# A change to a kernel

A Trainium2 kernel in Tile for eight cores. Each change is traced through the code before it is run; then its result is given, and at the end why.

## The inputs

From the reference program:

~~~python
kernel_name = 'mk_recurrent_d1_jaxref_r4_177763'
_drawn_inputs = setup_float32
def setup_float32(seed: int=0):
    np.random.seed(seed)
    _w = jnp.asarray
    def _L0_attn_setup():
        import jax, jax.numpy as jnp
        import numpy as np
        D_INNER = 512
        D_STATE = 16
        DT_RANK = 128
        BATCH = 2
        SEQLEN = 512
        key = jax.random.key(0)
        ks = jax.random.split(key, 5)
        x = jax.random.normal(ks[0], (BATCH, SEQLEN, D_INNER), dtype=jnp.float32)
        x_proj_w = jax.random.normal(ks[1], (DT_RANK + 2 * D_STATE, D_INNER), dtype=jnp.float32) * (1.0 / np.sqrt(D_INNER))
        dt_proj_w = jax.random.normal(ks[2], (D_INNER, DT_RANK), dtype=jnp.float32) * (1.0 / np.sqrt(DT_RANK))
        dt_proj_b = jax.random.normal(ks[3], (D_INNER,), dtype=jnp.float32) * 0.1
        a_init = jnp.broadcast_to(jnp.arange(1, D_STATE + 1, dtype=jnp.float32)[None, :], (D_INNER, D_STATE))
        A_log = jnp.log(a_init)
        D_param = jnp.ones((D_INNER,), dtype=jnp.float32)
        return {'x': x, 'x_proj_w': x_proj_w, 'dt_proj_w': dt_proj_w, 'dt_proj_b': dt_proj_b, 'A_log': A_log, 'D_param': D_param}
    _L0_attn_in = _L0_attn_setup()
    def _L0_ffn_setup():
        import jax, jax.numpy as jnp
        import numpy as np
        N, S, D = (8, 512, 512)
        O = 512
        E = 8
        K = 2
        key = jax.random.key(0)
        ks = jax.random.split(key, 5)
        scale_in = 1.0 / np.sqrt(D)
        x = jax.random.normal(ks[0], (N, S, D), dtype=jnp.float32)
        gate_w = jax.random.uniform(ks[1], (D, E), dtype=jnp.float32, minval=-scale_in, maxval=scale_in)
        gate_b = jax.random.uniform(ks[2], (E,), dtype=jnp.float32, minval=-scale_in, maxval=scale_in)
        expert_w = jax.random.uniform(ks[3], (E, D, O), dtype=jnp.float32, minval=-scale_in, maxval=scale_in)
        expert_b = jax.random.uniform(ks[4], (E, O), dtype=jnp.float32, minval=-scale_in, maxval=scale_in)
        return {'x': x, 'gate_w': gate_w, 'gate_b': gate_b, 'expert_w': expert_w, 'expert_b': expert_b}
    _L0_ffn_in = _L0_ffn_setup()
    _d = {'L0_attn_x': _L0_attn_in['x'], 'L0_attn_x_proj_w': _L0_attn_in['x_proj_w'], 'L0_attn_dt_proj_w': _L0_attn_in['dt_proj_w'], 'L0_attn_dt_proj_b': _L0_attn_in['dt_proj_b'], 'L0_attn_A_log': _L0_attn_in['A_log'], 'L0_attn_D_param': _L0_attn_in['D_param'], 'L0_ffn_gate_w': _L0_ffn_in['gate_w'], 'L0_ffn_gate_b': _L0_ffn_in['gate_b'], 'L0_ffn_expert_w': _L0_ffn_in['expert_w'], 'L0_ffn_expert_b': _L0_ffn_in['expert_b']}
    _x0 = _d['L0_attn_x']
    _d['L0_attn_x'] = jax.random.normal(jax.random.fold_in(jax.random.key(0), 1), (16, 512, 512), dtype=_x0.dtype)
    del _x0
    return _d
def setup_float32(seed=0):
    import zlib
    import numpy as np
    out = dict(_drawn_inputs(seed))
    spreads = {'L0_attn_D_param': (1.0, 0.2)}
    factors = {}
    for name, (base, spread) in spreads.items():
        noise = np.random.default_rng([zlib.crc32(name.encode()), seed]).standard_normal(out[name].shape)
        drawn = base * np.exp(spread * noise) if base else spread * noise
        out[name] = jnp.asarray(drawn.astype(out[name].dtype))
    for name, factor in factors.items():
        out[name] = (out[name] * factor).astype(out[name].dtype)
    return out
def setup_inputs():
    return {k: jnp.asarray(v).astype(jnp.bfloat16) for k, v in setup_float32(0).items()}
~~~

## The kernel

This version passes the check below.

~~~python
from concourse import mybir, bass
from concourse.masks import make_identity
dt = mybir.dt
ALU = mybir.AluOpType
AF = mybir.ActivationFunctionType
AX = mybir.AxisListType
BF = dt.bfloat16
F32 = dt.float32
EPS = 1e-5
NT = 23
def input_shard_spec():
    return {"L0_attn_x": (("core_a", "core_b", "hbm"), None, None)}
def kernel(tc, ins, outs):
    nc = tc.nc
    x = ins["L0_attn_x"]
    out = outs[0]
    groups = [list(range(8))]
    cm = tc.tile_pool(name="cst", bufs=1)
    cst = cm.__enter__()
    cw = tc.tile_pool(name="wrk", bufs=3)
    wrk = cw.__enter__()
    ce_ = tc.tile_pool(name="early", bufs=1)
    early = ce_.__enter__()
    cp = tc.tile_pool(name="ps", bufs=1, space=bass.MemoryType.PSUM)
    ps = cp.__enter__()
    cd = tc.tile_pool(name="dram", bufs=1, space=bass.MemoryType.DRAM)
    dram = cd.__enter__()
    UNITS = [(0, 1, 0, 2), (1, 1, 0, 2), (2, 2, 0, 1), (2, 2, 1, 1)]
    PW = [2048, 1024, 1024]
    every = [dram.tile([8, 128, w], BF, name=f"every{i}") for i, w in enumerate(PW)]
    ccm = tc.collective(replica_groups=groups, shared_outs=[e[:] for e in every], sems=3)
    cc = ccm.__enter__()
    xs = early.tile([128, 8, 512], BF, name="xs")
    xv = x.rearrange("b (kt p par) d -> par b p kt d", par=2, p=128)
    wxp = early.tile([128, 512], BF, name="wxp")
    wxb = early.tile([32, 512], BF, name="wxb")
    wdt = early.tile([128, 4, 128], BF, name="wdt")
    alog = early.tile([128, 4, 16], BF, name="alog")
    bdt_row = early.tile([1, 512], BF, name="bdt_row")
    dpar_row = early.tile([1, 512], BF, name="dpar_row")
    gw = early.tile([128, 4, 8], BF, name="gw")
    gb_row = early.tile([1, 8], BF, name="gb_row")
    nc.sync.dma_start(out=xs[:, 0:2, :], in_=xv[0, 0])
    nc.scalar.dma_start(out=xs[:, 2:4, :], in_=xv[0, 1])
    nc.sync.dma_start(out=xs[:, 4:6, :], in_=xv[1, 0])
    nc.scalar.dma_start(out=xs[:, 6:8, :], in_=xv[1, 1])
    nc.sync.dma_start(out=gw[:], in_=ins["L0_ffn_gate_w"].rearrange("(c p) e -> p c e", p=128))
    nc.scalar.dma_start(out=wxp[:], in_=ins["L0_attn_x_proj_w"][0:128, :])
    nc.sync.dma_start(out=wxb[:], in_=ins["L0_attn_x_proj_w"][128:160, :])
    nc.scalar.dma_start(out=wdt[:], in_=ins["L0_attn_dt_proj_w"].rearrange("(c p) r -> p c r", p=128))
    nc.sync.dma_start(out=bdt_row[:], in_=ins["L0_attn_dt_proj_b"][:].unsqueeze(0))
    nc.sync.dma_start(out=gb_row[:], in_=ins["L0_ffn_gate_b"][:].unsqueeze(0))
    nc.scalar.dma_start(out=alog[:], in_=ins["L0_attn_A_log"].rearrange("(c p) n -> p c n", p=128))
    nc.sync.dma_start(out=dpar_row[:], in_=ins["L0_attn_D_param"][:].unsqueeze(0))
    ident = cst.tile([128, 128], BF, name="ident")
    make_identity(nc, ident[:])
    ones = cst.tile([128, 128], BF, name="ones")
    nc.vector.memset(ones[:], 1.0)
    mhalf = cst.tile([128, 8], F32, name="mhalf")
    nc.vector.memset(mhalf[:], -0.5)
    zeros = early.tile([128, 512], BF, name="zeros")
    nc.vector.memset(zeros[:], 0.0)
    xsl = dram.tile([NT * 128, 512], BF, name="xsl")
    ysl = dram.tile([NT * 128, 512], BF, name="ysl")
    nc.sync.dma_start(out=xsl[:].rearrange("(i p) d -> p i d", p=128), in_=zeros[:].unsqueeze(1).broadcast_to([128, NT, 512]))
    dcat = cst.tile([128, 4, 3, 512], BF, name="dcat")
    nc.vector.memset(dcat[:, :, 2, :].rearrange("p c (b k) -> p c b k", b=2)[:, :, :, 0:1], 1e30)
    duo = cst.tile([128, 4, 2, 258], BF, name="duo")
    nc.vector.memset(duo[:, :, :, 0:1], 0.0)
    tri = early.tile([128, 128], BF, name="tri")
    nc.gpsimd.affine_select(out=tri[:], in_=ones[:], compare_op=ALU.is_gt, fill=0.0, base=0, pattern=[[1, 128]], channel_multiplier=-1)
    iota8 = early.tile([128, 8], F32, name="iota8")
    nc.gpsimd.iota(iota8[:], pattern=[[1, 8]], base=0, channel_multiplier=0, allow_small_or_imprecise_dtypes=True)
    iotaT = early.tile([128, NT], F32, name="iotaT")
    nc.gpsimd.iota(iotaT[:], pattern=[[1, NT]], base=0, channel_multiplier=0, allow_small_or_imprecise_dtypes=True)
    iotaP = early.tile([128, 1], F32, name="iotaP")
    nc.gpsimd.iota(iotaP[:], pattern=[[0, 1]], base=0, channel_multiplier=1, allow_small_or_imprecise_dtypes=True)
    ms = tc.manual_schedule()
    ms.__enter__()
    am = cst.tile([128, 4, 16], F32, name="am")
    pg = ps.tile([128, 8, 8], F32, name="pg", tag="y", bufs=1)
    xTs = {}
    def gate_tr(t, eng):
        pt = ps.tile([128, 4, 128], BF, name="ptx", tag="m", bufs=3)
        for c in range(4):
            nc.tensor.transpose(pt[:, c, :], xs[:, t, c * 128:(c + 1) * 128], ident[:])
        xT = early.tile([128, 4, 128], BF, name="xT", bufs=3)
        eng(xT[:], pt[:])
        xTs[t] = xT
    def gate_mm(t):
        for c in range(4):
            nc.tensor.matmul(pg[:, t, :], xTs[t][:, c, :], gw[:, c, :], start=(t == 0 and c == 0), stop=(t == 7 and c == 3))
    wxpT = early.tile([128, 4, 160], BF, name="wxpT")
    wdtT = early.tile([128, 512], BF, name="wdtT")
    gate_tr(0, nc.scalar.copy)
    gate_tr(1, nc.scalar.copy)
    gate_mm(0)
    gate_tr(2, nc.scalar.copy)
    gate_mm(1)
    pt = ps.tile([128, 4, 160], BF, name="ptw", tag="m", bufs=3)
    for c in range(4):
        nc.tensor.transpose(pt[:, c, 0:128], wxp[:, c * 128:(c + 1) * 128], ident[:])
        nc.tensor.transpose(pt[:, c, 128:160], wxb[:, c * 128:(c + 1) * 128], ident[0:32, 0:32])
    nc.scalar.copy(wxpT[:], pt[:])
    nc.scalar.activation(am[:], alog[:], AF.Exp)
    gate_mm(2)
    pt = ps.tile([128, 512], BF, name="ptd", tag="m", bufs=3)
    for c in range(4):
        nc.tensor.transpose(pt[:, c * 128:(c + 1) * 128], wdt[:, c, :], ident[:])
    nc.scalar.copy(wdtT[:], pt[:])
    mv = early.tile([128, 8, 2], F32, name="mv")
    rstd = early.tile([128, 8], F32, name="rstd")
    nmr = early.tile([128, 8], F32, name="nmr")
    xn = cst.tile([128, 8, 512], BF, name="xn")
    def stats(t):
        st = early.tile([128, 6], F32, name="st", bufs=2)
        nc.vector.bn_stats(st[:], xs[:, t, :])
        nc.vector.bn_aggr(mv[:, t, :], st[:])
    def stat_a(h0):
        sl = slice(h0, h0 + 4)
        nc.vector.tensor_scalar(rstd[:, sl], mv[:, sl, 1], EPS, None, ALU.add)
        nc.gpsimd.tensor_tensor(rstd[:, sl], rstd[:, sl], mhalf[:, sl], ALU.pow)
    def stat_b(h0):
        sl = slice(h0, h0 + 4)
        nc.vector.scalar_tensor_tensor(nmr[:, sl], mv[:, sl, 0], -1.0, rstd[:, sl], ALU.mult, ALU.mult)
    def norm(t):
        nc.vector.tensor_scalar(xn[:, t, :], xs[:, t, :], rstd[:, t:t + 1], nmr[:, t:t + 1], ALU.mult, ALU.add)
    for t in range(4):
        stats(t)
    stat_a(0)
    stats(4)
    stats(5)
    stat_b(0)
    for t in range(4):
        norm(t)
    stats(6)
    stats(7)
    stat_a(4)
    xnT = cst.tile([128, 4, 1024], BF, name="xnT")
    dtT = early.tile([128, 1024], BF, name="dtT")
    bcT = early.tile([32, 1024], BF, name="bcT")
    scr = dram.tile([32, 1024], BF, name="scr")
    def xn_tr(t, eng):
        pt = ps.tile([128, 4, 128], BF, name="ptx", tag="m", bufs=3)
        for c in range(4):
            nc.tensor.transpose(pt[:, c, :], xn[:, t, c * 128:(c + 1) * 128], ident[:])
        eng(xnT[:, :, t * 128:(t + 1) * 128], pt[:])
    def proj_dt(par, eng):
        sl = slice(par * 512, par * 512 + 512)
        pm = ps.tile([128, 512], F32, name="pdt", tag="u", bufs=3)
        for c in range(4):
            nc.tensor.matmul(pm[:], wxpT[:, c, 0:128], xnT[:, c, sl], start=(c == 0), stop=(c == 3))
        eng(dtT[:, sl], pm[:])
    def proj_bc(par, eng):
        sl = slice(par * 512, par * 512 + 512)
        pm = ps.tile([128, 512], F32, name="pbc", tag="u", bufs=3)
        for c in range(4):
            nc.tensor.matmul(pm[0:32, :], wxpT[:, c, 128:160], xnT[:, c, sl], start=(c == 0), stop=(c == 3))
        eng(bcT[:, sl], pm[0:32, :])
        nc.sync.dma_start(out=scr[:, sl], in_=bcT[:, sl])
    for t in range(4):
        xn_tr(t, nc.scalar.copy)
    gate_tr(3, nc.scalar.copy)
    stat_b(4)
    for t in range(4, 8):
        norm(t)
    proj_bc(0, nc.vector.tensor_copy)
    for t in range(4, 8):
        xn_tr(t, nc.scalar.copy if t % 2 == 0 else nc.vector.tensor_copy)
    proj_bc(1, nc.vector.tensor_copy)
    proj_dt(0, nc.vector.tensor_copy)
    proj_dt(1, nc.vector.tensor_copy)
    be = cst.tile([128, 16, 512], BF, name="be")
    ce = cst.tile([128, 16, 512], BF, name="ce")
    co = cst.tile([128, 16, 512], BF, name="co")
    for q in range(4):
        nsl = slice(q * 4, q * 4 + 4)
        nc.sync.dma_start(out=be[:, nsl, :], in_=scr[q * 4:q * 4 + 4, 511:1023].partition_broadcast(128))
        nc.sync.dma_start(out=co[:, nsl, :], in_=scr[16 + q * 4:20 + q * 4, 512:1024].partition_broadcast(128))
        nc.sync.dma_start(out=ce[:, nsl, :], in_=scr[16 + q * 4:20 + q * 4, 0:512].partition_broadcast(128))
    pc = ps.tile([128, 512], F32, name="pcol", tag="m", bufs=3)
    for c in range(4):
        nc.tensor.matmul(pc[:, c:c + 1], bdt_row[0:1, c * 128:(c + 1) * 128], ones[0:1, 0:1], start=(c == 0), stop=False)
    for c in range(4):
        nc.tensor.matmul(pc[:, 4 + c:5 + c], dpar_row[0:1, c * 128:(c + 1) * 128], ones[0:1, 0:1], start=False, stop=False)
    for c in range(4):
        nc.tensor.matmul(pc[:, 8:16], ones[:], gw[:, c, :], start=False, stop=False)
    nc.tensor.matmul(pc[:, 16:24], ones[0:1, :], gb_row[:], start=False, stop=True)
    cols = cst.tile([128, 24], F32, name="cols")
    nc.vector.tensor_copy(cols[:], pc[:, 0:24])
    nc.vector.tensor_scalar(am[:], am[:], -1.0, None, ALU.mult)
    softs = []
    for c in range(4):
        for par in range(2):
            pm = ps.tile([128, 512], F32, name="pdl", tag="u", bufs=3)
            nc.tensor.matmul(pm[:], wdtT[:, c * 128:(c + 1) * 128], dtT[:, par * 512:par * 512 + 512], start=True, stop=True)
            softs.append(nc.scalar.activation(dcat[:, c, par, :], pm[:], AF.Softplus, bias=cols[:, c:c + 1]))
            if c == 0 and par == 0:
                pb = ps.tile([128, 8, 32], BF, name="pbct", tag="m", bufs=3)
                for t in range(8):
                    nc.tensor.transpose(pb[:, t, :], bcT[:, t * 128:(t + 1) * 128], ident[0:32, 0:32])
                bct = cst.tile([128, 8, 32], F32, name="bct")
                nc.vector.tensor_copy(bct[:], pb[:])
    dut = cst.tile([128, 8, 512], BF, name="dut")
    k2 = lambda ap: ap.rearrange("p (b k) -> p b k", b=2)
    def prep(c, eng):
        nc.vector.tensor_tensor(k2(dcat[:, c, 2, :])[:, :, 1:256], k2(dcat[:, c, 0, :])[:, :, 1:256],
                                k2(dcat[:, c, 1, :])[:, :, 0:255], ALU.add)
        due = wrk.tile([128, 512], BF, name="due", bufs=1)
        eng.tensor_tensor(due[:], dcat[:, c, 0, :], xnT[:, c, 0:512], ALU.mult)
        nc.vector.tensor_tensor(duo[:, c, :, 1:257], k2(dcat[:, c, 1, :]), k2(xnT[:, c, 512:1024]), ALU.mult)
        pt = ps.tile([128, 4, 128], BF, name="ptu", tag="m", bufs=3)
        for k in range(4):
            nc.tensor.transpose(pt[:, k, :], due[:, k * 128:(k + 1) * 128], ident[:])
        nc.vector.tensor_copy(dut[:, 0:4, c * 128:(c + 1) * 128], pt[:])
    def prep_odd(c):
        pt = ps.tile([128, 4, 128], BF, name="ptu", tag="m", bufs=3)
        for k in range(4):
            nc.tensor.transpose(pt[:, k, :], duo[:, c, k // 2, 1 + (k % 2) * 128:129 + (k % 2) * 128], ident[:])
        nc.scalar.copy(dut[:, 4:8, c * 128:(c + 1) * 128], pt[:])
    diagB = cst.tile([128, 4, 16, 128], BF, name="diagB")
    def mk_diag(q, split):
        for j in range(2):
            for k in range(4):
                n = q * 2 + j
                if split and j == 1:
                    nc.scalar.activation(diagB[:, k, n, :], ident[:], AF.Copy, scale=bct[:, k, n:n + 1])
                else:
                    nc.vector.tensor_scalar(diagB[:, k, n, :], ident[:], bct[:, k, n:n + 1], None, ALU.mult)
    diagD = cst.tile([128, 4, 128], BF, name="diagD")
    diagS = cst.tile([128, 4, 128], BF, name="diagS")
    GRP = [(u, q) for u in range(4) for q in range(8)]
    NG = len(GRP)
    st8 = [dict() for _ in range(NG)]
    yt = {}
    def blk(u, i):
        c0, ncn, b0, nb = UNITS[u]
        if ncn == 1:
            return i, c0, i
        return b0 * 2 + i % 2, c0 + i // 2, (i % 2) * 2 + i // 2
    def bc4(u, a, nsl):
        c0, ncn, b0, nb = UNITS[u]
        v = a[:, nsl, :].rearrange("p n (b k) -> p n b k", b=2)
        if ncn == 2:
            v = v[:, :, b0:b0 + 1, :].broadcast_to([128, 2, 2, 256])
        return v
    f4 = lambda ap: ap.rearrange("p n (b k) -> p n b k", b=2)
    def exps(i, dep=None):
        u, q = GRP[i]
        c0, ncn, b0, nb = UNITS[u]
        E = wrk.tile([128, 3, 2, 512], BF, name="E")
        st8[i]["E"] = E
        for j in range(2):
            n = q * 2 + j
            if ncn == 1:
                ii = [nc.scalar.activation(E[:, :, j, :], dcat[:, c0, :, :], AF.Exp, scale=am[:, c0, n:n + 1])]
            else:
                ii = [nc.scalar.activation(E[:, :, j, s * 256:(s + 1) * 256], dcat[:, c0 + s, :, b0 * 256:(b0 + 1) * 256],
                                           AF.Exp, scale=am[:, c0 + s, n:n + 1]) for s in range(2)]
            if dep is not None:
                for a in ii:
                    for s in dep:
                        tc.add_manual_dep(a.ins, s.ins.name, mybir.DependencyInfo(mybir.DependencyClass.NoSync, mybir.DependencyReason.DATA), reason="one table set")
    def mulG(i):
        u, q = GRP[i]
        G = wrk.tile([128, 2, 512], BF, name="G")
        st8[i]["G"] = G
        nc.gpsimd.tensor_tensor(f4(G[:]), bc4(u, co, slice(q * 2, q * 2 + 2)), f4(st8[i]["E"][:, 1]), ALU.mult)
    def mulT(i):
        u, q = GRP[i]
        c0, ncn, b0, nb = UNITS[u]
        t1 = wrk.tile([128, 2, 512], BF, name="t1", bufs=2)
        st8[i]["t1"] = t1
        if ncn == 1:
            du = duo[:, c0, :, 0:256]
        else:
            du = duo[:, c0:c0 + 2, b0, 0:256]
        nc.vector.tensor_tensor(f4(t1[:]), bc4(u, be, slice(q * 2, q * 2 + 2)), du.unsqueeze(1).broadcast_to([128, 2, 2, 256]), ALU.mult)
        nc.vector.tensor_tensor(t1[:], t1[:], st8[i]["E"][:, 0], ALU.mult)
    def udiag(i):
        u, q = GRP[i]
        st8[i]["u"] = []
        for j in range(2):
            up = ps.tile([128, 512], F32, name="u", tag="u", bufs=3)
            st8[i]["u"].append(up)
            for m in range(4):
                k, c, _ = blk(u, m)
                nc.tensor.matmul(up[:, m * 128:(m + 1) * 128], dut[:, k, c * 128:(c + 1) * 128], diagB[:, k, q * 2 + j, :],
                                 start=(m == 0), stop=False)
    def uident(i):
        for j in range(2):
            nc.tensor.matmul(st8[i]["u"][j][:], ident[:], st8[i]["t1"][:, j, :], start=False, stop=True)
    def scans(i):
        h = wrk.tile([128, 2, 512], BF, name="h")
        st8[i]["h"] = h
        for j in range(2):
            nc.vector.tensor_tensor_scan(h[:, j, :], st8[i]["E"][:, 2, j, :], st8[i]["u"][j][:], 0.0, ALU.mult, ALU.add)
    def mulPe(i):
        nc.vector.tensor_tensor(st8[i]["G"][:], st8[i]["G"][:], st8[i]["h"][:], ALU.mult)
    def mulPo(i):
        u, q = GRP[i]
        po = wrk.tile([128, 2, 512], BF, name="po")
        st8[i]["po"] = po
        eng = nc.vector if i in DVE_PO else nc.gpsimd
        eng.tensor_tensor(f4(po[:]), bc4(u, ce, slice(q * 2, q * 2 + 2)), f4(st8[i]["h"][:]), ALU.mult)
    def start_y(u):
        y = ps.tile([128, 8, 128], F32, name="y", tag="y", bufs=1)
        yt[u] = y
        for par in range(2):
            for m in range(4):
                k, c, o = blk(u, m)
                t = par * 4 + k
                nc.tensor.matmul(y[:, par * 4 + o, :], xnT[:, c, t * 128:(t + 1) * 128], diagD[:, c, :], start=(m == 0), stop=False)
        for m in range(4):
            k, c, o = blk(u, m)
            nc.tensor.matmul(y[:, 4 + o, :], diagS[:, k, :], dut[:, 4 + k, c * 128:(c + 1) * 128], start=False, stop=False)
    def yacc(i):
        u, q = GRP[i]
        if q == 0:
            start_y(u)
        y = yt[u]
        for j in range(2):
            for par in range(2):
                src = st8[i]["G"] if par else st8[i]["po"]
                for m in range(4):
                    _, _, o = blk(u, m)
                    nc.tensor.matmul(y[:, par * 4 + o, :], src[:, j, m * 128:(m + 1) * 128], ident[:], start=False,
                                     stop=(q == 7 and j == 1 and m == 3))
    prep(0, nc.vector)
    mk_diag(0, False)
    exps(0)
    gate_mm(3)
    for t in range(4, 8):
        gate_tr(t, nc.vector.tensor_copy)
        gate_mm(t)
    udiag(0)
    lg = early.tile([128, 8, 8], F32, name="lg")
    lt = early.tile([128, 8, 8], F32, name="lt")
    B88 = [128, 8, 8]
    bt = lambda ap: ap.unsqueeze(1).broadcast_to(B88)
    be_ = lambda ap: ap.unsqueeze(2).broadcast_to(B88)
    nc.vector.tensor_tensor(lg[:], pg[:], be_(rstd[:]), ALU.mult)
    nc.vector.tensor_tensor(lt[:], bt(cols[:, 8:16]), be_(nmr[:]), ALU.mult)
    nc.vector.tensor_tensor(lg[:], lg[:], lt[:], ALU.add)
    nc.vector.tensor_tensor(lg[:], lg[:], bt(cols[:, 16:24]), ALU.add)
    mx = early.tile([128, 8, 8], F32, name="mx")
    ix = early.tile([128, 8, 8], dt.uint32, name="ix")
    for t in range(8):
        nc.vector.max(mx[:, t, :], lg[:, t, :])
        nc.vector.max_index(ix[:, t, :], mx[:, t, :], lg[:, t, :])
    ixf = early.tile([128, 2, 8], F32, name="ixf")
    nc.vector.tensor_copy(ixf[:], ix[:, :, 0:2].rearrange("p t k -> p k t"))
    oh = early.tile([128, 2, 8, 8], F32, name="oh")
    for k in range(2):
        nc.vector.tensor_tensor(oh[:, k], bt(iota8[:]), be_(ixf[:, k, :]), ALU.is_equal)
    sel = early.tile([128, 9, 8], BF, name="sel")
    nc.vector.memset(sel[:, 8, :], 0.0)
    nc.vector.tensor_tensor(sel[:, 0:8], oh[:, 0], oh[:, 1], ALU.add)
    pr = ps.tile([128, 9, 8], F32, name="pr", tag="m", bufs=3)
    nc.tensor.matmul(pr[:], tri[:], sel[:], start=True, stop=False)
    for t in range(8):
        nc.tensor.matmul(pr[:, t + 1:9, :], ones[:], sel[:, t:t + 1, :].broadcast_to([128, 8 - t, 8]), start=False, stop=(t == 7))
    ci = early.tile([128, 2, 8], dt.int32, name="ci")
    nc.vector.tensor_scalar(ci[:, 0], pr[:, 8, :], 127.0, None, ALU.add)
    nc.vector.tensor_scalar(ci[:, 1], ci[:, 0], 7, None, ALU.logical_shift_right)
    ntl = early.tile([128, 8], F32, name="ntl")
    nc.vector.tensor_copy(ntl[:], ci[:, 1])
    incl = early.tile([128, 8], F32, name="incl")
    o8 = early.tile([128, 8], F32, name="o8")
    nc.vector.memset(o8[:], 1.0)
    nc.vector.tensor_tensor_scan(incl[:], o8[:], ntl[:], 0.0, ALU.mult, ALU.add)
    sb8 = early.tile([128, 8], F32, name="sb8")
    nc.vector.tensor_tensor(sb8[:], incl[:], ntl[:], ALU.subtract)
    nc.vector.tensor_scalar(sb8[:], sb8[:], 128.0, None, ALU.mult)
    S = early.tile([128, 8, 8], F32, name="S")
    nc.vector.tensor_tensor(S[:], pr[:, 0:8, :], bt(sb8[:]), ALU.add)
    slot = cst.tile([128, 2, 8], dt.int32, name="slot")
    for k in range(2):
        sk = early.tile([128, 8, 8], F32, name=f"sk{k}")
        nc.vector.tensor_tensor(sk[:], S[:], oh[:, k], ALU.mult)
        sf = early.tile([128, 8], F32, name=f"sf{k}")
        nc.vector.reduce_sum(sf[:], sk[:], axis=AX.X)
        nc.vector.tensor_copy(slot[:, k, :], sf[:])
    ge = early.tile([8, NT, 8], F32, name="ge")
    nc.vector.tensor_tensor(ge[:], iotaT[0:8, :].unsqueeze(2).broadcast_to([8, NT, 8]), incl[0:8, :].unsqueeze(1).broadcast_to([8, NT, 8]), ALU.is_ge)
    ef = early.tile([8, NT], F32, name="ef")
    nc.vector.reduce_sum(ef[:], ge[:], axis=AX.X)
    nc.vector.tensor_scalar(ef[:], ef[:], 7.0, None, ALU.min)
    eid = cst.tile([1, NT], dt.int32, name="eid")
    nc.vector.tensor_copy(eid[:], ef[0:1, :])
    ohT = cst.tile([8, NT], BF, name="ohT")
    nc.vector.tensor_scalar(ohT[:], ef[:], iotaP[0:8, 0:1], None, ALU.is_equal)
    bcp = early.tile([128, 4, 16], F32, name="bcp")
    nc.vector.tensor_tensor(bcp[:], bct[:, 4:8, 0:16], bct[:, 4:8, 16:32], ALU.mult)
    bcs = early.tile([128, 4], F32, name="bcs")
    nc.vector.reduce_sum(bcs[:], bcp[:], axis=AX.X)
    for k in range(4):
        nc.vector.tensor_scalar(diagS[:, k, :], ident[:], bcs[:, k:k + 1], None, ALU.mult)
    for c in range(4):
        nc.vector.tensor_scalar(diagD[:, c, :], ident[:], cols[:, 4 + c:5 + c], None, ALU.mult)
    mk_diag(1, True)
    mulG(0)
    mulT(0)
    uident(0)
    exps(1)
    def scatter(t):
        for k in range(2):
            nc.gpsimd.indirect_dma_start(out=xsl[:, :], out_offset=bass.IndirectOffsetOnAxis(ap=slot[:, k, t:t + 1], axis=0),
                                         in_=xn[:, t, :], in_offset=None)
    ce_.__exit__(None, None, None)
    cl = tc.tile_pool(name="late", bufs=1)
    late = cl.__enter__()
    wex = late.tile([128, 8, 4, 512], BF, name="wex")
    web = cst.tile([8, 512], BF, name="web")
    def load_wex(e):
        nc.sync.dma_start(out=wex[:, e], in_=ins["L0_ffn_expert_w"][e].rearrange("(c p) o -> p c o", p=128))
    nc.sync.dma_start(out=web[:], in_=ins["L0_ffn_expert_b"][:, :])
    xgs = {}
    def load_xg(i):
        xg = wrk.tile([128, 2, 512], BF, name="xg", bufs=2)
        i1 = min(NT, i + 2)
        nc.sync.dma_start(out=xg[:, 0:i1 - i, :], in_=xsl[i * 128:i1 * 128, :].rearrange("(i p) d -> p i d", p=128))
        xgs[i] = xgs[i + 1] = xg
    def moe_tile(i):
        xg = xgs[i]
        e = nc.tensor.value_load(eid[0:1, i:i + 1], min_val=0, max_val=7)
        pt = ps.tile([128, 4, 128], BF, name="ptg", tag="m", bufs=3)
        for c in range(4):
            nc.tensor.transpose(pt[:, c, :], xg[:, i % 2, c * 128:(c + 1) * 128], ident[:])
        xgT = wrk.tile([128, 4, 128], BF, name="xgT", bufs=2)
        nc.scalar.copy(xgT[:], pt[:])
        z = ps.tile([128, 512], F32, name="z", tag="m", bufs=3)
        nc.tensor.matmul(z[:], ohT[:, i:i + 1].broadcast_to([8, 128]), web[:], start=True, stop=False)
        for c in range(4):
            nc.tensor.matmul(z[:], xgT[:, c, :], wex[:, bass.ds(e, 1), c, :], start=False, stop=(c == 3))
        r = wrk.tile([128, 512], BF, name="r", bufs=2)
        nc.scalar.activation(r[:], z[:], AF.Relu)
        nc.sync.dma_start(out=ysl[i * 128:(i + 1) * 128, :], in_=r[:])
    yks = {}
    def gather(t):
        yk = wrk.tile([128, 2, 512], BF, name="yk", bufs=2)
        yks[t] = yk
        for k in range(2):
            nc.gpsimd.indirect_dma_start(out=yk[:, k], out_offset=None, in_=ysl[:, :],
                                         in_offset=bass.IndirectOffsetOnAxis(ap=slot[:, k, t:t + 1], axis=0))
    g = xn
    def combine(t):
        yk = yks[t]
        nc.vector.tensor_tensor(yk[:, 0], yk[:, 0], yk[:, 1], ALU.add)
        nc.scalar.activation(yk[:, 1], yk[:, 0], AF.Tanh, scale=0.25)
        nc.vector.scalar_tensor_tensor(g[:, t, :], yk[:, 1], 1.0, yk[:, 0], ALU.add, ALU.mult)
    ysb = cst.tile([128, 8, 256], BF, name="ysb")
    def evac_y(u):
        nc.scalar.activation(ysb[:, :, u * 128:(u + 1) * 128], yt[u][:], AF.Copy, scale=0.25)
    def send(i, piece, csl, bsl):
        nb = bsl.stop - bsl.start
        w = csl.stop - csl.start
        inc = cc.remote_dma_broadcast_einops(every[i][:], piece.rearrange("p t d -> p (t d)"), remote_sem=cc.sems[i],
                                             repeat="R p f -> S R p f")
        cc.wait_inc(cc.sems[i], inc, acquire=[every[i][:]])
        ov = out.rearrange("(r b) (kt p par) d -> r par b p kt d", r=8, par=2, p=128)
        for r in range(8):
            for par in range(2):
                eng = nc.sync
                if nb == 2:
                    o = ov[r, par, :, :, :, csl].rearrange("b p kt d -> p (b kt) d")
                else:
                    o = ov[r, par, bsl.start, :, :, csl]
                eng.dma_start(out=o, in_=every[i][r, :, :].rearrange("p (q k d) -> q p k d", q=2, d=w)[par])
    xvo = x.rearrange("b (kt p par) d -> par p b kt d", par=2, p=128)
    def load_x(csl, bsl):
        nb = bsl.stop - bsl.start
        w = csl.stop - csl.start
        xr = wrk.tile([128, 4 * nb, w], BF, name=f"xr{nb}", bufs=1)
        for par in range(2):
            for b in range(nb):
                o = par * 2 * nb + b * 2
                nc.sync.dma_start(out=xr[:, o:o + 2, :], in_=xvo[par, :, bsl.start + b, :, csl])
        return xr
    def finish01():
        csl = slice(0, 256)
        xr = load_x(csl, slice(0, 2))
        nc.vector.tensor_tensor(ysb[:], ysb[:], g[:, :, csl], ALU.mult)
        nc.vector.tensor_tensor(ysb[:], ysb[:], xr[:], ALU.add)
        send(0, ysb[:], csl, slice(0, 2))
    pre_x = {}
    def finish_b(u):
        c0, ncn, b0, nb = UNITS[u]
        csl = slice(256, 512)
        xr = load_x(csl, slice(b0, b0 + 1))
        piece = wrk.tile([128, 4, 256], BF, name="piece", bufs=1)
        y4 = yt[u][:].rearrange("p (t s) d -> p t (s d)", s=2)
        for par in range(2):
            s = slice(par * 2, par * 2 + 2)
            t0 = par * 4 + b0 * 2
            nc.vector.scalar_tensor_tensor(piece[:, s, :], y4[:, s, :], 0.25, g[:, t0:t0 + 2, csl], ALU.mult, ALU.mult)
        nc.vector.tensor_tensor(piece[:], piece[:], xr[:], ALU.add)
        send(1 + b0, piece[:], csl, slice(b0, b0 + 1))
    hooks = {i: [] for i in range(NG)}
    for i in range(4):
        hooks[i] += [lambda t=i: scatter(2 * t), lambda t=i: scatter(2 * t + 1)]
        hooks[i] += [lambda e=i: load_wex(2 * e), lambda e=i: load_wex(2 * e + 1)]
    for i in range(6):
        hooks[i].append(lambda q=i + 2: mk_diag(q, False))
    hooks[0].append(lambda: prep_odd(0))
    hooks[4] += [lambda: prep(1, nc.vector)]
    hooks[5] += [lambda: prep_odd(1)]
    hooks[10] += [lambda: prep(2, nc.vector)]
    hooks[11] += [lambda: prep_odd(2)]
    hooks[12] += [lambda: prep(3, nc.vector)]
    hooks[13] += [lambda: prep_odd(3)]
    hooks[3].append(lambda: load_xg(0))
    for i in range(NT):
        it = 4 + i * 7 // 12
        if i % 2 == 0 and i + 2 < NT:
            hooks[it].append(lambda i=i: load_xg(i + 2))
        hooks[it].append(lambda i=i: moe_tile(i))
    for t in range(8):
        hooks[18 + t // 2].append(lambda t=t: gather(t))
        hooks[19 + t // 2].append(lambda t=t: combine(t))
    hooks[23].append(finish01)
    hooks[25].append(lambda: finish_b(2))
    DVE_PO = {0, 1, 2, 3, 18, 19, 20, 21}
    for i in range(NG):
        scans(i)
        if i + 1 < NG:
            mulG(i + 1)
            mulT(i + 1)
            udiag(i + 1)
        if i > 0:
            yacc(i - 1)
            if GRP[i - 1] == (0, 7):
                evac_y(0)
            if GRP[i - 1] == (1, 7):
                evac_y(1)
            if GRP[i - 1] == (2, 7):
                pass
        if i + 1 < NG:
            uident(i + 1)
        mulPe(i)
        mulPo(i)
        if i + 2 < NG:
            exps(i + 2)
        for f in hooks[i]:
            f()
    yacc(NG - 1)
    finish_b(3)
    ms.__exit__(None, None, None)
    ccm.__exit__(None, None, None)
    for m in (cd, cp, cl, cw, cm):
        m.__exit__(None, None, None)
~~~

## The check

Each version is built for the chip and then run in the instruction-level simulator with its race detector on. The run must end, and the outputs must be finite and agree with the reference within bounds. A version can fail by a data race, a semaphore race, a deadlock, NaN or inf, wrong values, a read of memory that it has not written, or a refusal by the build. The simulator fills memory that was never written with NaN and refuses most reads of bytes that still belong to an earlier tile. Tile gives a tile its slot at its first write; tiles of one tag take their slots in the order in which the code first writes them, while other ready work may be reordered; a deadlock over slots is found when the kernel is built.

## Change 1, to the kernel above

~~~diff
--- before.py
+++ after.py
@@ -62,7 +62,10 @@
     nc.vector.memset(zeros[:], 0.0)
     xsl = dram.tile([NT * 128, 512], BF, name="xsl")
     ysl = dram.tile([NT * 128, 512], BF, name="ysl")
-    nc.sync.dma_start(out=xsl[:].rearrange("(i p) d -> p i d", p=128), in_=zeros[:].unsqueeze(1).broadcast_to([128, NT, 512]))
+    def zfill(i0, i1):
+        nc.sync.dma_start(out=xsl[i0 * 128:i1 * 128, :].rearrange("(i p) d -> p i d", p=128),
+                          in_=zeros[:].unsqueeze(1).broadcast_to([128, i1 - i0, 512]))
+    zfill(0, 14)
     dcat = cst.tile([128, 4, 3, 512], BF, name="dcat")
     nc.vector.memset(dcat[:, :, 2, :].rearrange("p c (b k) -> p c b k", b=2)[:, :, :, 0:1], 1e30)
     duo = cst.tile([128, 4, 2, 258], BF, name="duo")
@@ -77,6 +80,8 @@
     nc.gpsimd.iota(iotaP[:], pattern=[[0, 1]], base=0, channel_multiplier=1, allow_small_or_imprecise_dtypes=True)
     ms = tc.manual_schedule()
     ms.__enter__()
+    warm = early.tile([128, 1], BF, name="warm")
+    nc.scalar.activation(warm[:], ones[:, 0:1], AF.Exp)
     am = cst.tile([128, 4, 16], F32, name="am")
     pg = ps.tile([128, 8, 8], F32, name="pg", tag="y", bufs=1)
     xTs = {}
@@ -92,22 +97,23 @@
             nc.tensor.matmul(pg[:, t, :], xTs[t][:, c, :], gw[:, c, :], start=(t == 0 and c == 0), stop=(t == 7 and c == 3))
     wxpT = early.tile([128, 4, 160], BF, name="wxpT")
     wdtT = early.tile([128, 512], BF, name="wdtT")
-    gate_tr(0, nc.scalar.copy)
-    gate_tr(1, nc.scalar.copy)
-    gate_mm(0)
-    gate_tr(2, nc.scalar.copy)
-    gate_mm(1)
+    for t in range(4):
+        gate_tr(t, nc.scalar.copy)
+        if t > 0:
+            gate_mm(t - 1)
     pt = ps.tile([128, 4, 160], BF, name="ptw", tag="m", bufs=3)
     for c in range(4):
         nc.tensor.transpose(pt[:, c, 0:128], wxp[:, c * 128:(c + 1) * 128], ident[:])
         nc.tensor.transpose(pt[:, c, 128:160], wxb[:, c * 128:(c + 1) * 128], ident[0:32, 0:32])
     nc.scalar.copy(wxpT[:], pt[:])
-    nc.scalar.activation(am[:], alog[:], AF.Exp)
-    gate_mm(2)
+    for t in range(4, 8):
+        gate_tr(t, nc.scalar.copy)
+        gate_mm(t - 1)
     pt = ps.tile([128, 512], BF, name="ptd", tag="m", bufs=3)
     for c in range(4):
         nc.tensor.transpose(pt[:, c * 128:(c + 1) * 128], wdt[:, c, :], ident[:])
     nc.scalar.copy(wdtT[:], pt[:])
+    gate_mm(7)
     mv = early.tile([128, 8, 2], F32, name="mv")
     rstd = early.tile([128, 8], F32, name="rstd")
     nmr = early.tile([128, 8], F32, name="nmr")
@@ -158,18 +164,30 @@
             nc.tensor.matmul(pm[0:32, :], wxpT[:, c, 128:160], xnT[:, c, sl], start=(c == 0), stop=(c == 3))
         eng(bcT[:, sl], pm[0:32, :])
         nc.sync.dma_start(out=scr[:, sl], in_=bcT[:, sl])
+    cols = cst.tile([128, 24], F32, name="cols")
+    def pcol():
+        pc = ps.tile([128, 512], F32, name="pcol", tag="m", bufs=3)
+        for c in range(4):
+            nc.tensor.matmul(pc[:, c:c + 1], bdt_row[0:1, c * 128:(c + 1) * 128], ones[0:1, 0:1], start=(c == 0), stop=False)
+        for c in range(4):
+            nc.tensor.matmul(pc[:, 4 + c:5 + c], dpar_row[0:1, c * 128:(c + 1) * 128], ones[0:1, 0:1], start=False, stop=False)
+        for c in range(4):
+            nc.tensor.matmul(pc[:, 8:16], ones[:], gw[:, c, :], start=False, stop=False)
+        nc.tensor.matmul(pc[:, 16:24], ones[0:1, :], gb_row[:], start=False, stop=True)
+        nc.scalar.copy(cols[:], pc[:, 0:24])
     for t in range(4):
         xn_tr(t, nc.scalar.copy)
-    gate_tr(3, nc.scalar.copy)
+    nc.scalar.activation(am[:], alog[:], AF.Exp)
+    pcol()
     stat_b(4)
     for t in range(4, 8):
         norm(t)
     proj_bc(0, nc.vector.tensor_copy)
     for t in range(4, 8):
         xn_tr(t, nc.scalar.copy if t % 2 == 0 else nc.vector.tensor_copy)
-    proj_bc(1, nc.vector.tensor_copy)
     proj_dt(0, nc.vector.tensor_copy)
     proj_dt(1, nc.vector.tensor_copy)
+    proj_bc(1, nc.vector.tensor_copy)
     be = cst.tile([128, 16, 512], BF, name="be")
     ce = cst.tile([128, 16, 512], BF, name="ce")
     co = cst.tile([128, 16, 512], BF, name="co")
@@ -178,28 +196,19 @@
         nc.sync.dma_start(out=be[:, nsl, :], in_=scr[q * 4:q * 4 + 4, 511:1023].partition_broadcast(128))
         nc.sync.dma_start(out=co[:, nsl, :], in_=scr[16 + q * 4:20 + q * 4, 512:1024].partition_broadcast(128))
         nc.sync.dma_start(out=ce[:, nsl, :], in_=scr[16 + q * 4:20 + q * 4, 0:512].partition_broadcast(128))
-    pc = ps.tile([128, 512], F32, name="pcol", tag="m", bufs=3)
-    for c in range(4):
-        nc.tensor.matmul(pc[:, c:c + 1], bdt_row[0:1, c * 128:(c + 1) * 128], ones[0:1, 0:1], start=(c == 0), stop=False)
-    for c in range(4):
-        nc.tensor.matmul(pc[:, 4 + c:5 + c], dpar_row[0:1, c * 128:(c + 1) * 128], ones[0:1, 0:1], start=False, stop=False)
-    for c in range(4):
-        nc.tensor.matmul(pc[:, 8:16], ones[:], gw[:, c, :], start=False, stop=False)
-    nc.tensor.matmul(pc[:, 16:24], ones[0:1, :], gb_row[:], start=False, stop=True)
-    cols = cst.tile([128, 24], F32, name="cols")
-    nc.vector.tensor_copy(cols[:], pc[:, 0:24])
-    nc.vector.tensor_scalar(am[:], am[:], -1.0, None, ALU.mult)
+        if q == 0:
+            zfill(14, NT)
     softs = []
+    bct = cst.tile([128, 8, 32], F32, name="bct")
     for c in range(4):
         for par in range(2):
             pm = ps.tile([128, 512], F32, name="pdl", tag="u", bufs=3)
             nc.tensor.matmul(pm[:], wdtT[:, c * 128:(c + 1) * 128], dtT[:, par * 512:par * 512 + 512], start=True, stop=True)
             softs.append(nc.scalar.activation(dcat[:, c, par, :], pm[:], AF.Softplus, bias=cols[:, c:c + 1]))
-            if c == 0 and par == 0:
+            if c == 0 and par == 1:
                 pb = ps.tile([128, 8, 32], BF, name="pbct", tag="m", bufs=3)
                 for t in range(8):
                     nc.tensor.transpose(pb[:, t, :], bcT[:, t * 128:(t + 1) * 128], ident[0:32, 0:32])
-                bct = cst.tile([128, 8, 32], F32, name="bct")
                 nc.vector.tensor_copy(bct[:], pb[:])
     dut = cst.tile([128, 8, 512], BF, name="dut")
     k2 = lambda ap: ap.rearrange("p (b k) -> p b k", b=2)
@@ -245,28 +254,25 @@
             v = v[:, :, b0:b0 + 1, :].broadcast_to([128, 2, 2, 256])
         return v
     f4 = lambda ap: ap.rearrange("p n (b k) -> p n b k", b=2)
-    def exps(i, dep=None):
+    def exps(i, js=(0, 1)):
         u, q = GRP[i]
         c0, ncn, b0, nb = UNITS[u]
-        E = wrk.tile([128, 3, 2, 512], BF, name="E")
-        st8[i]["E"] = E
-        for j in range(2):
+        if 0 in js:
+            st8[i]["E"] = wrk.tile([128, 3, 2, 512], BF, name="E")
+        E = st8[i]["E"]
+        for j in js:
             n = q * 2 + j
             if ncn == 1:
                 ii = [nc.scalar.activation(E[:, :, j, :], dcat[:, c0, :, :], AF.Exp, scale=am[:, c0, n:n + 1])]
             else:
                 ii = [nc.scalar.activation(E[:, :, j, s * 256:(s + 1) * 256], dcat[:, c0 + s, :, b0 * 256:(b0 + 1) * 256],
                                            AF.Exp, scale=am[:, c0 + s, n:n + 1]) for s in range(2)]
-            if dep is not None:
-                for a in ii:
-                    for s in dep:
-                        tc.add_manual_dep(a.ins, s.ins.name, mybir.DependencyInfo(mybir.DependencyClass.NoSync, mybir.DependencyReason.DATA), reason="one table set")
     def mulG(i):
         u, q = GRP[i]
         G = wrk.tile([128, 2, 512], BF, name="G")
         st8[i]["G"] = G
         nc.gpsimd.tensor_tensor(f4(G[:]), bc4(u, co, slice(q * 2, q * 2 + 2)), f4(st8[i]["E"][:, 1]), ALU.mult)
-    def mulT(i):
+    def mulTa(i):
         u, q = GRP[i]
         c0, ncn, b0, nb = UNITS[u]
         t1 = wrk.tile([128, 2, 512], BF, name="t1", bufs=2)
@@ -276,25 +282,23 @@
         else:
             du = duo[:, c0:c0 + 2, b0, 0:256]
         nc.vector.tensor_tensor(f4(t1[:]), bc4(u, be, slice(q * 2, q * 2 + 2)), du.unsqueeze(1).broadcast_to([128, 2, 2, 256]), ALU.mult)
+    def mulTb(i):
+        t1 = st8[i]["t1"]
         nc.vector.tensor_tensor(t1[:], t1[:], st8[i]["E"][:, 0], ALU.mult)
-    def udiag(i):
+    def udiag(i, j):
         u, q = GRP[i]
-        st8[i]["u"] = []
-        for j in range(2):
-            up = ps.tile([128, 512], F32, name="u", tag="u", bufs=3)
-            st8[i]["u"].append(up)
-            for m in range(4):
-                k, c, _ = blk(u, m)
-                nc.tensor.matmul(up[:, m * 128:(m + 1) * 128], dut[:, k, c * 128:(c + 1) * 128], diagB[:, k, q * 2 + j, :],
-                                 start=(m == 0), stop=False)
-    def uident(i):
-        for j in range(2):
-            nc.tensor.matmul(st8[i]["u"][j][:], ident[:], st8[i]["t1"][:, j, :], start=False, stop=True)
-    def scans(i):
-        h = wrk.tile([128, 2, 512], BF, name="h")
-        st8[i]["h"] = h
-        for j in range(2):
-            nc.vector.tensor_tensor_scan(h[:, j, :], st8[i]["E"][:, 2, j, :], st8[i]["u"][j][:], 0.0, ALU.mult, ALU.add)
+        up = ps.tile([128, 512], F32, name="u", tag="u", bufs=3)
+        st8[i]["u", j] = up
+        for m in range(4):
+            k, c, _ = blk(u, m)
+            nc.tensor.matmul(up[:, m * 128:(m + 1) * 128], dut[:, k, c * 128:(c + 1) * 128], diagB[:, k, q * 2 + j, :],
+                             start=(m == 0), stop=False)
+    def uident(i, j):
+        nc.tensor.matmul(st8[i]["u", j][:], ident[:], st8[i]["t1"][:, j, :], start=False, stop=True)
+    def scan(i, j):
+        if j == 0:
+            st8[i]["h"] = wrk.tile([128, 2, 512], BF, name="h", bufs=2)
+        nc.vector.tensor_tensor_scan(st8[i]["h"][:, j, :], st8[i]["E"][:, 2, j, :], st8[i]["u", j][:], 0.0, ALU.mult, ALU.add)
     def mulPe(i):
         nc.vector.tensor_tensor(st8[i]["G"][:], st8[i]["G"][:], st8[i]["h"][:], ALU.mult)
     def mulPo(i):
@@ -326,14 +330,13 @@
                     _, _, o = blk(u, m)
                     nc.tensor.matmul(y[:, par * 4 + o, :], src[:, j, m * 128:(m + 1) * 128], ident[:], start=False,
                                      stop=(q == 7 and j == 1 and m == 3))
+    nc.vector.tensor_scalar(am[:], am[:], -1.0, None, ALU.mult)
     prep(0, nc.vector)
     mk_diag(0, False)
+    mulTa(0)
     exps(0)
-    gate_mm(3)
-    for t in range(4, 8):
-        gate_tr(t, nc.vector.tensor_copy)
-        gate_mm(t)
-    udiag(0)
+    udiag(0, 0)
+    udiag(0, 1)
     lg = early.tile([128, 8, 8], F32, name="lg")
     lt = early.tile([128, 8, 8], F32, name="lt")
     B88 = [128, 8, 8]
@@ -347,6 +350,7 @@
     ix = early.tile([128, 8, 8], dt.uint32, name="ix")
     for t in range(8):
         nc.vector.max(mx[:, t, :], lg[:, t, :])
+    for t in range(8):
         nc.vector.max_index(ix[:, t, :], mx[:, t, :], lg[:, t, :])
     ixf = early.tile([128, 2, 8], F32, name="ixf")
     nc.vector.tensor_copy(ixf[:], ix[:, :, 0:2].rearrange("p t k -> p k t"))
@@ -399,14 +403,12 @@
     for c in range(4):
         nc.vector.tensor_scalar(diagD[:, c, :], ident[:], cols[:, 4 + c:5 + c], None, ALU.mult)
     mk_diag(1, True)
-    mulG(0)
-    mulT(0)
-    uident(0)
-    exps(1)
+    SC = "scatter"
     def scatter(t):
         for k in range(2):
-            nc.gpsimd.indirect_dma_start(out=xsl[:, :], out_offset=bass.IndirectOffsetOnAxis(ap=slot[:, k, t:t + 1], axis=0),
-                                         in_=xn[:, t, :], in_offset=None)
+            ii = nc.gpsimd.indirect_dma_start(out=xsl[:, :], out_offset=bass.IndirectOffsetOnAxis(ap=slot[:, k, t:t + 1], axis=0),
+                                              in_=xn[:, t, :], in_offset=None)
+            tc.declare_no_dep(ii.ins, group="scatter", reason="the slots of all tokens are distinct")
     ce_.__exit__(None, None, None)
     cl = tc.tile_pool(name="late", bufs=1)
     late = cl.__enter__()
@@ -421,18 +423,21 @@
         i1 = min(NT, i + 2)
         nc.sync.dma_start(out=xg[:, 0:i1 - i, :], in_=xsl[i * 128:i1 * 128, :].rearrange("(i p) d -> p i d", p=128))
         xgs[i] = xgs[i + 1] = xg
-    def moe_tile(i):
+    moe = {}
+    def moe_a(i):
         xg = xgs[i]
-        e = nc.tensor.value_load(eid[0:1, i:i + 1], min_val=0, max_val=7)
         pt = ps.tile([128, 4, 128], BF, name="ptg", tag="m", bufs=3)
         for c in range(4):
             nc.tensor.transpose(pt[:, c, :], xg[:, i % 2, c * 128:(c + 1) * 128], ident[:])
         xgT = wrk.tile([128, 4, 128], BF, name="xgT", bufs=2)
+        moe[i] = xgT
         nc.scalar.copy(xgT[:], pt[:])
+    def moe_b(i):
+        e = nc.tensor.value_load(eid[0:1, i:i + 1], min_val=0, max_val=7)
         z = ps.tile([128, 512], F32, name="z", tag="m", bufs=3)
         nc.tensor.matmul(z[:], ohT[:, i:i + 1].broadcast_to([8, 128]), web[:], start=True, stop=False)
         for c in range(4):
-            nc.tensor.matmul(z[:], xgT[:, c, :], wex[:, bass.ds(e, 1), c, :], start=False, stop=(c == 3))
+            nc.tensor.matmul(z[:], moe[i][:, c, :], wex[:, bass.ds(e, 1), c, :], start=False, stop=(c == 3))
         r = wrk.tile([128, 512], BF, name="r", bufs=2)
         nc.scalar.activation(r[:], z[:], AF.Relu)
         nc.sync.dma_start(out=ysl[i * 128:(i + 1) * 128, :], in_=r[:])
@@ -467,80 +472,116 @@
                 else:
                     o = ov[r, par, bsl.start, :, :, csl]
                 eng.dma_start(out=o, in_=every[i][r, :, :].rearrange("p (q k d) -> q p k d", q=2, d=w)[par])
+    xrs = {}
     xvo = x.rearrange("b (kt p par) d -> par p b kt d", par=2, p=128)
-    def load_x(csl, bsl):
+    def load_x(key, csl, bsl):
         nb = bsl.stop - bsl.start
         w = csl.stop - csl.start
-        xr = wrk.tile([128, 4 * nb, w], BF, name=f"xr{nb}", bufs=1)
+        xr = wrk.tile([128, 4 * nb, w], BF, name=f"xr{key}", bufs=1)
+        xrs[key] = xr
         for par in range(2):
             for b in range(nb):
                 o = par * 2 * nb + b * 2
                 nc.sync.dma_start(out=xr[:, o:o + 2, :], in_=xvo[par, :, bsl.start + b, :, csl])
-        return xr
     def finish01():
         csl = slice(0, 256)
-        xr = load_x(csl, slice(0, 2))
+        xr = xrs[0]
         nc.vector.tensor_tensor(ysb[:], ysb[:], g[:, :, csl], ALU.mult)
         nc.vector.tensor_tensor(ysb[:], ysb[:], xr[:], ALU.add)
         send(0, ysb[:], csl, slice(0, 2))
     pre_x = {}
+    pieces = {}
+    def evac_b():
+        piece = wrk.tile([128, 4, 256], BF, name="piece", bufs=1)
+        pieces[2] = piece
+        nc.scalar.activation(piece[:], yt[2][:].rearrange("p (t s) d -> p t (s d)", s=2), AF.Copy, scale=0.25)
     def finish_b(u):
-        c0, ncn, b0, nb = UNITS[u]
+        b0 = UNITS[u][2]
         csl = slice(256, 512)
-        xr = load_x(csl, slice(b0, b0 + 1))
-        piece = wrk.tile([128, 4, 256], BF, name="piece", bufs=1)
+        xr = xrs[1 + b0]
+        if u == 2:
+            piece = pieces[2][:]
+        else:
+            piece = wrk.tile([128, 2, 512], BF, name="yk", bufs=2)[:].rearrange("p t (k d) -> p (t k) d", d=256)
         y4 = yt[u][:].rearrange("p (t s) d -> p t (s d)", s=2)
         for par in range(2):
             s = slice(par * 2, par * 2 + 2)
             t0 = par * 4 + b0 * 2
-            nc.vector.scalar_tensor_tensor(piece[:, s, :], y4[:, s, :], 0.25, g[:, t0:t0 + 2, csl], ALU.mult, ALU.mult)
-        nc.vector.tensor_tensor(piece[:], piece[:], xr[:], ALU.add)
-        send(1 + b0, piece[:], csl, slice(b0, b0 + 1))
+            if u == 2:
+                nc.vector.tensor_tensor(piece[:, s, :], piece[:, s, :], g[:, t0:t0 + 2, csl], ALU.mult)
+            else:
+                nc.vector.scalar_tensor_tensor(piece[:, s, :], y4[:, s, :], 0.25, g[:, t0:t0 + 2, csl], ALU.mult, ALU.mult)
+        nc.vector.tensor_tensor(piece, piece, xr[:], ALU.add)
+        send(1 + b0, piece, csl, slice(b0, b0 + 1))
     hooks = {i: [] for i in range(NG)}
+    hookA = {i: [] for i in range(NG)}
+    hookB = {i: [] for i in range(NG)}
     for i in range(4):
-        hooks[i] += [lambda t=i: scatter(2 * t), lambda t=i: scatter(2 * t + 1)]
         hooks[i] += [lambda e=i: load_wex(2 * e), lambda e=i: load_wex(2 * e + 1)]
     for i in range(6):
-        hooks[i].append(lambda q=i + 2: mk_diag(q, False))
+        hooks[i].append(lambda q=i + 2: mk_diag(q, q < 5))
     hooks[0].append(lambda: prep_odd(0))
+    for t in range(3, 8):
+        hooks[(t - 3) // 2].append(lambda t=t: scatter(t))
     hooks[4] += [lambda: prep(1, nc.vector)]
     hooks[5] += [lambda: prep_odd(1)]
     hooks[10] += [lambda: prep(2, nc.vector)]
     hooks[11] += [lambda: prep_odd(2)]
     hooks[12] += [lambda: prep(3, nc.vector)]
     hooks[13] += [lambda: prep_odd(3)]
-    hooks[3].append(lambda: load_xg(0))
+    hooks[2].append(lambda: load_xg(0))
     for i in range(NT):
-        it = 4 + i * 7 // 12
+        it = 3 + i * 2 // 3
         if i % 2 == 0 and i + 2 < NT:
             hooks[it].append(lambda i=i: load_xg(i + 2))
-        hooks[it].append(lambda i=i: moe_tile(i))
+        hookA[it].append(lambda i=i: moe_a(i))
+        hookB[it + 1].append(lambda i=i: moe_b(i))
+    hooks[14] += [lambda: load_x(0, slice(0, 256), slice(0, 2)), lambda: load_x(1, slice(256, 512), slice(0, 1)),
+                  lambda: load_x(2, slice(256, 512), slice(1, 2))]
     for t in range(8):
-        hooks[18 + t // 2].append(lambda t=t: gather(t))
-        hooks[19 + t // 2].append(lambda t=t: combine(t))
-    hooks[23].append(finish01)
-    hooks[25].append(lambda: finish_b(2))
-    DVE_PO = {0, 1, 2, 3, 18, 19, 20, 21}
+        hooks[19 + t // 2].append(lambda t=t: gather(t))
+        hooks[20 + t // 2].append(lambda t=t: combine(t))
+    hooks[24].append(finish01)
+    hooks[26].append(lambda: finish_b(2))
+    DVE_PO = {0, 1, 2, 19, 20, 21, 22}
+    scatter(0)
+    mulTb(0)
+    uident(0, 0)
+    uident(0, 1)
+    scatter(1)
+    mulTa(1)
+    exps(1)
+    mulG(0)
+    scatter(2)
     for i in range(NG):
-        scans(i)
-        if i + 1 < NG:
+        nx = i + 1 < NG
+        scan(i, 0)
+        if nx:
             mulG(i + 1)
-            mulT(i + 1)
-            udiag(i + 1)
+            udiag(i + 1, 0)
+            mulTb(i + 1)
+        scan(i, 1)
+        if i + 2 < NG:
+            mulTa(i + 2)
+            exps(i + 2, (0,))
+        mulPe(i)
+        mulPo(i)
         if i > 0:
             yacc(i - 1)
-            if GRP[i - 1] == (0, 7):
-                evac_y(0)
-            if GRP[i - 1] == (1, 7):
-                evac_y(1)
+            if GRP[i - 1] in ((0, 7), (1, 7)):
+                evac_y(GRP[i - 1][0])
             if GRP[i - 1] == (2, 7):
-                pass
-        if i + 1 < NG:
-            uident(i + 1)
-        mulPe(i)
-        mulPo(i)
+                evac_b()
+        if nx:
+            uident(i + 1, 0)
+            udiag(i + 1, 1)
+            uident(i + 1, 1)
+        for f in hookB[i]:
+            f()
         if i + 2 < NG:
-            exps(i + 2)
+            exps(i + 2, (1,))
+        for f in hookA[i]:
+            f()
         for f in hooks[i]:
             f()
     yacc(NG - 1)
~~~

### Trace

1. Hunks in order.
- The zero fill of `xsl` is split: `zfill(0, 14)` early, `zfill(14, NT)` inside the `be/co/ce` loads.
- A `warm` tile and one Exp are added.
- Gate transposes and matmuls are grouped early (tags `m`, `xT`, `y`).
- `pcol()` becomes a function, with a scalar copy into `cols`. The `am` Exp moves, and its negation moves to before `prep(0)`. `proj_bc(1)` moves after `proj_dt`, and the `bct` transposes move to `par == 1`.
- `exps` takes `js`. `mulT`, `udiag`, `uident` and `scans` are split. `h` drops to 2 buffers.
- `max` and `max_index` run in separate loops. Scatters carry `declare_no_dep`.
- `moe_tile` becomes `moe_a`/`moe_b`. `xr` becomes three tiles. `evac_b` is new, and the last piece uses tag `yk`.
- The hooks and the main loop are reordered.

2. Zero fill. Are all 23 tiles of `xsl` written before use? `zfill` covers rows 0–1791 and 1792–2943, together 23*128. Both are traced before the first `scatter(0)`, and `zeros` is memset before either. Pad rows therefore hold zeros when `load_xg` reads them. Both fills stand ahead of `ce_.__exit__`, so `wex`, which later takes those bytes, waits for them.

3. Gate. `xT` has 3 buffers. Write order on PE is tr0, tr1, mm0, tr2, mm1, tr3, mm2, ptw, tr4, mm3, up to tr7, mm6, ptd, mm7. `xT3` takes slot 0, freed by mm0. `xT4` takes slot 1, freed by mm1. `xT7` takes slot 1 again, freed by mm4. The scalar copies wait only on transposes and gate matmuls already issued. `start` is set only at t=0, c=0 and `stop` only at t=7, c=3. `pg` is alone in its slot while it is live, and `lg` reads it after mm7. This closes.

4. `pcol`. `cols` is written by `nc.scalar.copy(cols[:], pc[:, 0:24])` before the first Softplus with `bias=cols[...]`. Its matmuls start once at column 0, which clears the bank's bits; each later column finds its bit clear and overwrites, as the Trainium skill's PSUM page states, and the four `gw` matmuls on columns 8–15 accumulate. ScalarE may read PSUM and write SBUF. `am` is written by Exp, negated on Vector before `prep(0)`, then read in `exps(0)`: correct sign.

5. `bct`. The transposes read all 1024 columns of `bcT`, with both `proj_bc` copies traced earlier. The `be/co/ce` reads of `scr` also follow both stores. `mk_diag(0)` follows the `bct` copy.

6. Tag `u`, 3 buffers. Number (i,j) as 2i+j. Udiag(0,0), (0,1) and (1,0) fill the slots. (1,1) needs `scan(0, 0)`, issued at the top of trip 0. In trip i, (i+1,0) takes the slot of (i-1,1), scanned in the trip before. (i+1,1) takes that of (i,0), scanned at this trip's start. Could PE block the scan it waits for? `scan(i, 0)` needs `uident(i, 0)`, issued in trip i-1 ahead of these. No cycle at i=0, 15 or 30.

7. `t1`, 2 buffers. `mulTa(0)` and `mulTa(1)` are written before the loop. `mulTa(i+2)` reuses `t1(i)`, whose last reader is `uident(i, 1)`, issued on PE in trip i-1 (before the loop for i=0). That matmul needs `udiag(i, 1)`, which needs `scan(i-1, 0)`, earlier on Vector. No loop.

8. `E`, `h`, `G`, `po`. `exps(i+2, (0,))` takes the slot of `E(i-1)`. Its readers are mulG, mulTb and both scans of i-1, all issued by trip i-1. Half j=1 is written at the end of trip i, before `mulTb(i+2)` in trip i+1 reads it. `h(i)` reuses `h(i-2)`, read by mulPe/mulPo in trip i-2. `G(i+1)` reuses `G(i-2)`, read by `yacc(i-2)` in trip i-1, and that waits on products issued earlier still. With `po` at 3 buffers, `po(i)` reuses `po(i-3)`, consumed by `yacc(i-3)` in trip i-2. These hold.

9. Does `mulTa`, now two trips ahead, read `duo` too early? Unit 1 begins at i=8, so `mulTa(8)` and `exps(8)` run in trip 6; `prep(1)` is in `hooks[4]`. Unit 2 begins at 16, so trip 14; `prep(2)` and `prep(3)` are at 10 and 12. `prep_odd(0)` in `hooks[0]` precedes `start_y(0)` in trip 1. `mk_diag(q)` in `hooks[q-2]` precedes `udiag(q, 0)` in trip q-1.

10. Scatter. t=3,4 go to `hooks[0]`, 5,6 to 1 and 7 to 2, followed by `load_xg(0)` in the same list. Are the slots distinct, as the declaration claims? `slot` is the expert's base (a multiple of 128) plus an exclusive rank from `tri` and the running `ones` sums. A token's two choices come from the top two positions, so they go to different experts, and no row repeats. The group names only scatters; fills and loads are outside it. How the builder records that group is not printed.

11. MoE. `it = 3 + i*2//3` gives 3, 3, 4, 5, 5, 6, …, 17. Trip 3 runs a0, a1. Trip 4 runs b0, b1, then a2. Trip 5 runs b2, then a3, a4. `xgT` has 2 buffers: a2 needs b0, a3 needs b1, a4 needs b2, all earlier. `load_xg(4)` in `hooks[4]` reuses `xg(0)`, read by a0 and a1 in trip 3. `load_xg(6)` in `hooks[5]` reuses `xg(2)`, read by a2 and by a3, which runs in `hookA[5]` before it. The last: `load_xg(22)` in `hooks[16]`, a22 in trip 17, b22 in trip 18. All of `wex` is loaded by `hooks[3]`, ahead of b0.

12. Gathers start in `hooks[19]`, after b22's store in trip 18. `hooks[20]` runs combine 0, 1, then gather 2, 3, so `yk` with 2 buffers turns over. Combine 7 is in `hooks[23]`, and `finish01` in 24.

13. PSUM tag `y`, 1 buffer. `evac_y(0)` in trip 8 precedes `start_y(1)` in trip 9. `evac_b()` in trip 24 precedes `start_y(3)` in 25. `finish_b(2)` in 26 builds the view `y4` of `yt[2]`, but under `u == 2` no instruction reads it; the data comes from `piece`. A view alone is no access.

14. Last piece. A `[128, 2, 512]` tile viewed as `(t k) d` is 4 by 256 with stride 256, so the flattening in `send` is contiguous. The `yk` slot is free after the combines. The 0.25 is applied once on each path.

15. Space. `xr` goes from 4+2 KiB to 4+2+2 KiB, and `h` gives back 2 KiB. `warm` sits in `early`, which is smaller than the 32 KiB `wex`. Tag `m` keeps 3 banks, `u` 3 and `y` 2: eight.

16. Names. No call to `mulT`, `scans` or `moe_tile` remains; `SC` is unused. `DVE_PO` is set before the loop calls `mulPo`.

17. Weighing. No step leads to a fault. The riskiest new access is the unordered group of scatters into `xsl`; it is closed by the distinct rows from `S` and by `load_xg(0)` standing after `scatter(7)`. The remaining doubt is the builder's handling of that group. The forecast is a pass.

Verdict before the run: it passes the check (chance of passing: 82 in 100).

### Result

The version passed the check.

## Why change 1 passed

A near version deadlocked:

~~~text
concourse.bass_interp.DeadlockException: Deadlock detected!
Tile y_2597 (needed by I-2598, InstMatmult from kernel.py::317) is waiting for a slot of tag 'y' (without tag= or offset=, a tile's tag is its name) of pool 'ps' (bufs=1); all of that tag's slots are held by y_2064.
Tile E_2714 (needed by I-2715, InstActivation from kernel.py::268) is waiting for a slot of tag 'E' (without tag= or offset=, a tile's tag is its name) of pool 'wrk' (bufs=3); all of that tag's slots are held by E_2527, E_2591, E_2648.
[cut]
~~~

From that version to this one:

~~~diff
--- before.py
+++ after.py
@@ -491,16 +491,27 @@
         send(0, ysb[:], csl, slice(0, 2))
     pre_x = {}
+    pieces = {}
+    def evac_b():
+        piece = wrk.tile([128, 4, 256], BF, name="piece", bufs=1)
+        pieces[2] = piece
+        nc.scalar.activation(piece[:], yt[2][:].rearrange("p (t s) d -> p t (s d)", s=2), AF.Copy, scale=0.25)
     def finish_b(u):
-        c0, ncn, b0, nb = UNITS[u]
+        b0 = UNITS[u][2]
         csl = slice(256, 512)
         xr = xrs[1 + b0]
-        piece = wrk.tile([128, 4, 256], BF, name="piece", bufs=1)
+        if u == 2:
+            piece = pieces[2][:]
+        else:
+            piece = wrk.tile([128, 2, 512], BF, name="yk", bufs=2)[:].rearrange("p t (k d) -> p (t k) d", d=256)
         y4 = yt[u][:].rearrange("p (t s) d -> p t (s d)", s=2)
         for par in range(2):
             s = slice(par * 2, par * 2 + 2)
             t0 = par * 4 + b0 * 2
-            nc.vector.scalar_tensor_tensor(piece[:, s, :], y4[:, s, :], 0.25, g[:, t0:t0 + 2, csl], ALU.mult, ALU.mult)
-        nc.vector.tensor_tensor(piece[:], piece[:], xr[:], ALU.add)
-        send(1 + b0, piece[:], csl, slice(b0, b0 + 1))
+            if u == 2:
+                nc.vector.tensor_tensor(piece[:, s, :], piece[:, s, :], g[:, t0:t0 + 2, csl], ALU.mult)
+            else:
+                nc.vector.scalar_tensor_tensor(piece[:, s, :], y4[:, s, :], 0.25, g[:, t0:t0 + 2, csl], ALU.mult, ALU.mult)
+        nc.vector.tensor_tensor(piece, piece, xr[:], ALU.add)
+        send(1 + b0, piece, csl, slice(b0, b0 + 1))
     hooks = {i: [] for i in range(NG)}
     hookA = {i: [] for i in range(NG)}
@@ -560,4 +571,6 @@
             if GRP[i - 1] in ((0, 7), (1, 7)):
                 evac_y(GRP[i - 1][0])
+            if GRP[i - 1] == (2, 7):
+                evac_b()
         if nx:
             uident(i + 1, 0)
~~~

It could most easily break at tag `y`, which has `bufs=1`. `yt[2]` is complete after `yacc(23)` in trip 24, and `start_y(3)` takes the slot inside `yacc(24)` in trip 25. Hunk 2 places `evac_b()` in trip 24. It copies `yt[2]` into `piece` on ScalarE, so the last read is queued before that matmul. Hunk 1 then makes `finish_b(2)` read `piece`, not `y4`.

In the near version the only read of `yt[2]` out of PSUM was in `finish_b(2)`, hook 26, on VectorE behind `scan(26, 0)`. That scan needs `uident(26, 0)`, which PE issues in trip 25 after `yacc(24)`. PE waits for the slot, VectorE for PE. The message names the first wait, that of `y_2597` for the slot held by `y_2064`; the second follows from the code's order. The `E_2714` line is likely a consequence: unscanned groups keep all three `E` slots.

The earlier passing kernel also had `start_y(3)` before `finish_b(2)` in code order. There the hook stood at 25, and VectorE's work ahead of it (`scans(25)`, `mulT(26)`, `mulPe(25)`) needed no PE instruction behind `yacc(24)`.

The rule, from the message and the code: a slot must not wait for a reader queued behind work that needs instructions which the waiting engine has queued behind the waiting one. The near version gave no program, so nothing reached a chip.

The trace in hindsight. The forecast was right. Step 13 decided it: "`evac_b()` in trip 24 precedes `start_y(3)` in 25", and under `u == 2` no instruction reads the `y4` view. Recounted, `GRP[23]` is (2, 7) and `GRP[24]` is (3, 0), so those trips are right. The step did not follow the queue cycle through `scan(26, 0)` that a late reader would close, though step 6 has the matching PE order. 

Step 10 rests partly on builder handling that is not printed. The result settles the doubt in step 17 about the scatter group for the simulator only; a chip was not run.

To carry over. When a hook that reads a single-buffered PSUM tile moves to a later trip, check whether that reader now sits behind a scan that needs matmuls queued after the tile's next allocation.
